# A change to a kernel

A Trainium2 kernel in raw Bass. Each change is traced through the code before it is run; then its result is given, and at the end why.

## The inputs

From the reference program:

~~~python
kernel_name = 'mk_early_fusion_d2_tok_img256_r4_d71518'
~~~

The reference program's inputs, by name, type and shape:

~~~text
x: float32 [16, 3, 128, 128]
txt: float32 [16, 128, 64]
L0_tok_W: float32 [64, 768]
L0_tok_b: float32 [64]
L0_attn_Wq: float32 [512, 64]
L0_attn_Wk: float32 [64, 64]
L0_attn_Wv: float32 [64, 64]
L0_attn_Wo: float32 [64, 512]
L0_ffn_Wg: float32 [64, 8]
L0_ffn_bg: float32 [8]
L0_ffn_W1: float32 [8, 64, 128]
L0_ffn_b1: float32 [8, 128]
L0_ffn_W2: float32 [8, 128, 64]
L0_ffn_b2: float32 [8, 64]
L1_attn_slow_W: float32 [1296, 64]
L1_attn_out_W: float32 [64, 256]
L1_attn_ln_g: float32 [64]
L1_attn_ln_b: float32 [64]
L1_ffn_attention_mask: float32 [8, 1, 1, 1024]
L1_ffn_wr: float32 [64, 1]
L1_ffn_br: float32 [1]
L1_ffn_w1: float32 [64, 256]
L1_ffn_b1: float32 [256]
L1_ffn_w2: float32 [256, 64]
L1_ffn_b2: float32 [64]
~~~

## The kernel

This version passes the check below. Parts that the changes do not touch are left out, as marked.

~~~python
import concourse.bass as bass
from concourse import mybir
from contextlib import ExitStack
F32 = mybir.dt.float32
F32R = mybir.dt.float32r
ALU = mybir.AluOpType
ACT = mybir.ActivationFunctionType
AXL = mybir.AxisListType
IMAGES, CHANNELS, SIDE, PATCH = 16, 3, 128, 16
GRID = SIDE // PATCH
D = 64
SEQ = GRID * GRID + 128
P = 128
TILES = IMAGES * SEQ // P
HEADS = 8
PAIRS = HEADS // 2
EXPERTS, HIDDEN = 8, 128
DH = 32
UNITS = 12
BOTH = 2 * UNITS
ROW = BOTH * DH
FFN_HIDDEN = 256
KEPT = SEQ // 2 - 1
EPS = 1e-5
def token_mixer_kernel(nc, x, txt, tok_W, tok_b, Wq, Wk, Wv, Wo, Wg, bg, W1, b1, W2, b2, slow_W, out_W,
                       ln_g, ln_b, wr, br, w1, fb1, w2, fb2, out):
    ctx = ExitStack()
    with ctx:
        ps = ctx.enter_context(nc.psum_tensor("ps", [P, 8, 512], F32))
        class Place:
            def __init__(self):
                self.stack = ExitStack()
            def __call__(self, name, shape, dtype=F32):
                return self.stack.enter_context(nc.sbuf_tensor(name, shape, dtype))
# ... lines 35 to 38 left out
        ident = sb("ident", [P, P])
        stat = sb("stat", [P, 2, TILES])
        slowT = sb("slowT", [D, HEADS, 162])
        WoutT = sb("WoutT", [P, 2, D])
# ... lines 43 to 105 left out
        fast = Place()
        KK = fast("keys", [P, IMAGES, ROW])[:, :, :]
        UU = fast("values", [P, IMAGES, ROW])[:, :, :]
        prod = fast("prod", [P, IMAGES, ROW])[:, :, :]
        o_tok = prod[:, 0:2, :].rearrange("p a r -> p (a r)").rearrange("p (t d) -> p t d", d=D)
        xT = fast("xT", [D, TILES * P])
        gram = fast("gram", [P, IMAGES, BOTH])
        coef = fast("coef", [P, IMAGES, BOTH])
        QE = fast("QE", [P, UNITS, 2, DH])
        relu_qk = fast("relu_qk", [P, UNITS, 2 * DH])
        exp_qk = fast("exp_qk", [P, UNITS, 2 * DH])
        beta = [fast(f"beta{i}", [P, UNITS, 2]) for i in range(2)]
        top = fast("top", [P, UNITS])
        rk_top = fast("rk_top", [P, UNITS])
        ksum = fast("ksum", [P, BOTH])
        qsum = fast("qsum", [P, BOTH])
        hs = [fast(f"hs{i}", [P, UNITS, DH]) for i in range(2)]
        hsT = fast("hsT", [P, 2, SEQ])
# ... lines 124 to 140 left out
        def sem(name):
            return ctx.enter_context(nc.semaphore(name))
# ... lines 143 to 149 left out
        vec = sem("vec")
# ... lines 151 to 161 left out
        proj_ready, raw_ready, rk_in, rk_exp, pre_used, hs_ready, soft_in, soft_exp, hsT_ready, hsT_evac, mixo_ready, mixo_used = (
            sem(n) for n in ("proj_ready", "raw_ready", "rk_in", "rk_exp", "pre_used", "hs_ready", "soft_in",
                             "soft_exp", "hsT_ready", "hsT_evac", "mixo_ready", "mixo_used"))
        wcol_ready, rank_vec, fup_ready, fgelu_done, fdown_ready, fy_vec, out_ready, stored = (
            sem(n) for n in ("wcol_ready", "rank_vec", "fup_ready", "fgelu_done", "fdown_ready", "fy_vec",
                             "out_ready", "stored"))
        fy_free = sem("fy_free")
        def wait(eng, s, value):
            if not (isinstance(value, int) and value <= 0):
                eng.wait_ge(s, value)
        def in_range(s):
            return not isinstance(s, int) or 0 <= s < IMAGES
        def attention_loop(eng, step):
            for s in range(4):
                step(s, s % 2, s // 2)
            with eng.Fori(2, IMAGES // 2 - 1) as q:
                for e in range(2):
                    step(q * 2 + e, e, q)
            for s in range(IMAGES - 2, IMAGES + 2):
                step(s, s % 2, s // 2)
        class Steps:
            def __init__(self, eng, s):
                self.eng, self.s, self.base, self.n = eng, s, 0, 0
            def then(self, ins):
                ins.then_inc(self.s, 1)
                self.n += 1
                self.eng.wait_ge(self.s, self.base + self.n)
        SLOW_BANKS = (0, 1, 4)
        SCALE = float(D // HEADS) ** -0.5
        def chunk(n):
            return (2 * (n // 3) - n % 3) % 3
        def columns(n, half):
            hd, r = 2 * (n // 3) + half, (n % 3 + half) % 3
            return (8 * r + hd - chunk(n)) // 3
        units = ps[:, 0:6, 0:324].rearrange("p b (s f) -> p b s f", s=2)
        def bs(a):
            return a.rearrange("p (b s) f -> p b s f", s=2)
        def f32(a):
            return a.bitcast(F32)
        block = ctx.enter_context(nc.Block())
        @block.sync
        def _(sp):
# ... lines 204 to 209 left out
            for half in range(2):
                rows_ = slice(D * half, D * half + D)
                sp.dma_start(W1_raw[rows_, :, :], W1.rearrange("e d k -> d e k")).then_inc(ld_moe, 16)
                sp.dma_start(fraw[rows_, FWG:FWG + EXPERTS], Wg).then_inc(ld_moe, 16)
                sp.dma_start(wr_raw[rows_, :], wr).then_inc(ld_moe, 16)
                sp.dma_start(fraw[rows_, FW1:FW1 + FFN_HIDDEN], w1).then_inc(ld_moe, 16)
# ... lines 216 to 223 left out
        def _(pool):
            pool.memset(ident[:, :], 0.0).then_inc(ident_set, 1)
            pool.wait_ge(ident_set, 1)
            pool.affine_select(out=ident[:, :], in_=ident[:, :], compare_op=ALU.not_equal, fill=1.0, base=0,
                               pattern=[[-1, P]], channel_multiplier=1).then_inc(ident_set, 1)
            for c in range(8):
                pool.dma_start(b2rep[8 * c:8 * c + 8, :], b2).then_inc(ld_rep, 16)
            for dst, src in ((bg_sb, bg), (tokb_sb, tok_b), (g_sb, ln_g), (b_sb, ln_b), (br_sb, br), (fb2_sb, fb2)):
                pool.dma_start(dst[:, :], src.partition_broadcast(P)).then_inc(ld_bias, 16)
            pool.wait_ge(ld_rep, 8 * 16)
            pool.tensor_copy(b2blk[:, :, :], b2rep[:, :].unsqueeze(1).to_broadcast([D, 8, D])).then_inc(b2_set, 1)
            pool.wait_ge(b2_set, 1)
            pool.affine_select(out=b2blk[:, :, :], in_=b2blk[:, :, :], compare_op=ALU.is_ge, fill=0.0, base=0,
                               pattern=[[-8, 8], [0, D]], channel_multiplier=1).then_inc(b2_set, 1)
            pool.wait_ge(b2_set, 2)
            pool.affine_select(out=b2blk[:, :, :], in_=b2blk[:, :, :], compare_op=ALU.is_ge, fill=0.0, base=7,
                               pattern=[[8, 8], [0, D]], channel_multiplier=-1).then_inc(b2_set, 1)
            pool.wait_ge(norm_ready, 4)
            masks = Steps(pool, masks_set)
            masks.then(pool.memset(earlier[:, :, :], 1.0))
            for rows_, k, base in ((slice(0, P), 0, 0), (slice(0, D), 1, P), (slice(D, P), 1, 0), (slice(0, P), 2, D)):
# ... lines 245 to 248 left out
        def _(act):
            for half in range(2):
                act.dma_start(Wq_raw[:, :, half, :], Wq.rearrange("(h k) c -> k h c", k=D)).then_inc(ld_attn, 16)
                act.dma_start(Wv_raw[:, half, :], Wv).then_inc(ld_attn, 16)
            act.dma_start(Wk_raw[:, :], Wk).then_inc(ld_attn, 16)
            act.dma_start(Wo_raw[:, :], Wo).then_inc(ld_attn, 16)
# ... lines 255 to 287 left out
            def std(k):
                act.wait_ge(var_ready, k + 1)
                act.activation(stat[:, 1, :], stat[:, 1, :], ACT.Sqrt).then_inc(std_ready, 1)
            def split_xT(k, high):
                for c in range(6):
                    act.wait_ge(tr_ready, 6 * k + c + 1)
                    act.activation(high[:, 512 * c:512 * c + 512], ps[:, c, :], ACT.Copy).then_inc(tr_evac_a, 1)
            std(0)
            split_xT(0, xTH)
            def q_halves(b, e):
                wait(act, score_ready, b * 6 - 6)
                for i in range(PAIRS):
                    act.wait_ge(qp_ready, b * 4 + (i + 1))
                    act.activation(Qs[e][:, 3 * i:3 * i + 3, :, :].rearrange("p r h u -> p h r u"),
                                   ps[:, i % 2, 0:2 * SEQ].rearrange("p (h r u) -> p h r u", h=2, r=3), ACT.Copy)\
                       .then_inc(q_high, 1)
            def exps(b, e):
                wait(act, g_ready, b - 1)
                wait(act, wos_ready, b - 1)
                for m in range(6):
                    act.wait_ge(max_ready, b * 6 + m + 1)
                    for s in range(2):
                        n = 2 * m + s
                        act.activation(probs[e][:, n, :], ps[:, 2 + m % 3, SEQ * s:SEQ * s + SEQ], ACT.Exp,
                                       bias=negmax[e][:, n:n + 1], accum_out=rowsum[e][:, n:n + 1]).then_inc(exp_done, 1)
            def evacuate_g(b, e):
                act.wait_ge(g_ready, b + 1)
                wait(act, mix_ready, b - 1)
                act.activation(Glo[e][:, :, :], ps[:, 6, 0:SEQ], ACT.Copy).then_inc(g_evac, 1)
                act.activation(Ghi[e][:, :, :], ps[0:D, 6, SEQ:2 * SEQ], ACT.Copy).then_inc(g_evac, 1)
            def attention_step(s, e, q):
                if in_range(s + 1):
                    q_halves(s + 1, 1 - e)
                if in_range(s):
                    exps(s, e)
                if in_range(s - 1):
                    evacuate_g(s - 1, 1 - e)
# ... lines 325 to 329 left out
            for c in range(3):
                act.activation(maskT[:, c, :], ps[0:D, 1, P * c:P * c + P], ACT.Copy).then_inc(maskT_evac, 1)
            with act.Fori(0, 6) as ch:
                for e in range(EXPERTS):
                    act.wait_ge(up_ready, ch * 8 + e + 1)
                    act.wait_ge(down_done, ch * 8 + (e - 2 if e >= 4 else 1))
                    act.activation(hid[e % 4], ps[:, e % 2, :], ACT.Gelu, bias=b1T[:, e:e + 1]).then_inc(gelu_done, 1)
            std(2)
            std(3)
            for c in range(0, 6, 2):
                act.wait_ge(tr_ready, 12 + c + 1)
                act.activation(xT[:, 512 * c:512 * c + 512], ps[0:D, c, :], ACT.Copy).then_inc(tr_evac_a, 1)
            def pre(t):
                act.wait_ge(proj_ready, t + 1)
                kt = KK[:, t, :].rearrange("p (u c d) -> p u c d", c=2, d=DH)
                ut = UU[:, t, :].rearrange("p (u f) -> p u f", f=2 * DH)
                act.activation(bs(kt[:, :, 1, :]), units[:, :, :, 64:96], ACT.Copy).then_inc(raw_ready, 1)
                act.activation(bs(ut), units[:, :, :, 96:160], ACT.Copy).then_inc(raw_ready, 1)
                wait(act, pre_used, t)
                act.activation(bs(relu_qk[:, :, :]), units[:, :, :, 0:64], ACT.Relu).then_inc(raw_ready, 1)
                act.activation(bs(exp_qk[:, :, :]), units[:, :, :, 0:64], ACT.Exp).then_inc(raw_ready, 1)
                act.activation(bs(beta[t % 2][:, :, :]), units[:, :, :, 160:162], ACT.Exp, scale=-1.0).then_inc(raw_ready, 1)
            def rk_softmax(t):
                act.wait_ge(rk_in, t + 1)
                kt = KK[:, t, :].rearrange("p (u c d) -> p u c d", c=2, d=DH)[:, :, 1, :]
                act.activation(kt, kt, ACT.Exp).then_inc(rk_exp, 1)
            pre(0)
            rk_softmax(0)
            for t in range(IMAGES):
                if t + 1 < IMAGES:
                    pre(t + 1)
                    act.wait_ge(soft_in, t + 1)
                    act.activation(QE[:, :, 1, :], QE[:, :, 1, :], ACT.Exp).then_inc(soft_exp, 1)
                    rk_softmax(t + 1)
                act.wait_ge(hsT_ready, t + 1)
                wait(act, mixo_ready, t)
                act.activation(hsT[:, :, 0:P], ps[:, 6, 0:2 * P].rearrange("p (c n) -> p c n", c=2), ACT.Copy)\
                   .then_inc(hsT_evac, 1)
                act.activation(hsT[:, :, P:SEQ], ps[:, 6, 2 * P:3 * P].rearrange("p (c n) -> p c n", c=2), ACT.Copy)\
                   .then_inc(hsT_evac, 1)
            std(4)
            split_xT(3, xTH3)
            with act.Fori(0, 3) as c2:
# ... lines 373 to 380 left out
        def _(pe):
            def mm(o, lhsT, rhs, start=True, stop=True):
                return pe.matmul(o, lhsT, rhs, start=start, stop=stop)
            def tr(o, in_):
                k = in_.shape[0]
                return pe.transpose(o, in_, ident[0:k, 0:k])
            def mm_split(o, lhsT, high, low):
                mm(o, lhsT, high, stop=False)
                return mm(o, lhsT, low, start=False)
# ... lines 390 to 428 left out
            def transpose_x(k, src, rows_):
                pe.wait_ge(norm_ready, k + 1)
                for t in range(TILES):
                    last = tr(ps[0:rows_, t // 4, P * (t % 4):P * (t % 4) + P], src[:, t])
                    if t % 4 == 3:
                        last.then_inc(tr_ready, 1)
            transpose_x(0, xn, P)
            pe.wait_ge(tr_evac_v, 6)
            def queries(b, e):
                high, low = (x_[:, bass.ds(b * SEQ, SEQ)].rearrange("c (u r) -> c r u", r=3) for x_ in (xTH, xTL))
                for i in range(PAIRS):
                    wait(pe, qp_evac, b * 4 + (i - 1))
                    mm_split(ps[:, i % 2, 0:SEQ], Nh[:, 2 * i, :], high, low)
                    mm_split(ps[:, i % 2, SEQ:SEQ + P], Nh[:, 2 * i + 1, :], high[:, 1:3, :], low[:, 1:3, :])
                    mm_split(ps[:, i % 2, SEQ + P:2 * SEQ], Nh[:, 2 * i + 1, :], high[:, 0:1, :], low[:, 0:1, :]).then_inc(qp_ready, 1)
            def scores(b, e):
                high, low = (x_[:, bass.ds(b * SEQ, SEQ)].rearrange("c (o j) -> c j o", j=3) for x_ in (xTH, xTL))
                for m in range(6):
                    pe.wait_ge(qp_evac, b * 4 + ((2 * m + 1) // 3 + 1))
                    wait(pe, exp_done, b * 12 + (2 * m - 4))
                    for s in range(2):
                        last = mm_split(ps[:, 2 + m % 3, SEQ * s:SEQ * s + SEQ], Qs[e][:, 2 * m + s, :, :], high, low)
                    last.then_inc(score_ready, 1)
            def values(b):
                wait(pe, v_evac, b * 3)
                mm_split(ps[:, 5, 0:SEQ], WvT[:, :], xTH[:, bass.ds(b * SEQ, SEQ)], xTL[:, bass.ds(b * SEQ, SEQ)]).then_inc(v_ready, 1)
            def mix(b, e):
                pe.wait_ge(g_evac, b * 2 + 2)
                pe.wait_ge(v_evac, b * 3 + 3)
                wait(pe, mix_used, b * 2)
                mm(ps[:, 7, 0:SEQ], Vlo[e][:, :, :], Glo[e][:, :, :], stop=False)
                mm(ps[:, 7, 0:SEQ], Vhi[e][:, :, :], Ghi[e][:, :, :], start=False).then_inc(mix_ready, 1)
# ... lines 461 to 500 left out
            def up(ch, e):
                mm_split(ps[:, e % 2, :], W1s[:, e, :], xTH[:, bass.ds(ch * 512, 512)], xTL[:, bass.ds(ch * 512, 512)])\
                    .then_inc(up_ready, 1)
            def down(ch, e):
                pe.wait_ge(gelu_done, ch * 8 + (e + 1))
                if e == 0:
                    pe.wait_ge(y_used, ch * 4 + 1)
                for s in range(4):
                    last = mm(ps[:, 2 + s, D * e:D * e + D], hid[e % 4][:, P * s:P * s + P], W2_sb[:, e, :])
                last.then_inc(down_done, 1)
            def experts(ch, more):
                for e in range(EXPERTS):
                    down(ch, e)
                    if e + 2 < EXPERTS:
                        up(ch, e + 2)
                    elif more:
                        up(ch + 1, e + 2 - EXPERTS)
# ... lines 518 to 524 left out
            pe.wait_ge(tr_evac_a, 12 + 3)
            pe.wait_ge(tr_evac_v, 12 + 3)
            def project(t):
                wait(pe, raw_ready, 5 * t)
                for b in range(4):
                    mm(ps[:, b, 0:324], xT[:, SEQ * t:SEQ * t + P], slowT[:, 2 * b:2 * b + 2, :])
                for b in range(2):
                    for half in range(2):
                        last = mm(ps[D * half:D * half + D, 4 + b, 0:324], xT[:, SEQ * t + P:SEQ * t + SEQ],
                                  slowT[:, 4 * half + 2 * b:4 * half + 2 * b + 2, :])
                last.then_inc(proj_ready, 1)
            project(0)
            for t in range(IMAGES):
                if t + 1 < IMAGES:
                    project(t + 1)
                pe.wait_ge(hs_ready, t + 1)
                wait(pe, hsT_evac, 2 * t)
                for c in range(3):
                    last = tr(ps[:, 6, P * c:P * c + P], hs[t % 2][:, 4 * c:4 * c + 4, :])
                last.then_inc(hsT_ready, 1)
                pe.wait_ge(hsT_evac, 2 * t + 2)
                wait(pe, mixo_used, 2 * t)
                if t % 2 == 0:
                    parts = ((ps[:, 7, 0:D], 0, P), (ps[0:D, 7, D:2 * D], P, SEQ))
                else:
                    parts = ((ps[D:P, 7, 0:D], 0, D), (ps[:, 7, D:2 * D], D, SEQ))
                for o, c0, c1 in parts:
                    for c in range(2):
                        last = mm(o, hsT[:, c, c0:c1], WoutT[:, c, :], start=(c == 0), stop=(c == 1))
                last.then_inc(mixo_ready, 1)
            transpose_x(3, xn, P)
            pe.wait_ge(tr_evac_v, 15 + 6)
            pe.wait_ge(ld_ffn, 16)
            for c in range(6):
# ... lines 559 to 562 left out
            def fup(ch, e):
                for a in range(2):
                    mm_split(ps[:, 2 * e + a, :], fsplit[:, FW1 + P * a:FW1 + P * a + P], xTH3[:, bass.ds(ch * 512, 512)],
                             xTL3[:, bass.ds(ch * 512, 512)]).then_inc(fup_ready, 1)
            def fdown(ch, e, c2):
                pe.wait_ge(fgelu_done, ch * 2 + 2)
                pe.wait_ge(fy_free, c2 * 2 + 1)
                for s in range(4):
                    for a in range(2):
                        last = mm(ps[:, 4 + e, D * s:D * s + D], fhid[e][:, a, P * s:P * s + P], w2_sb[:, a, :],
                                  start=(a == 0), stop=(a == 1))
                last.then_inc(fdown_ready, 1)
# ... lines 575 to 583 left out
        def _(dve):
# ... lines 585 to 608 left out
            def spread(a):
                return a.unsqueeze(2).to_broadcast([P, TILES, D])
            def layer_norm(k, src, dst, cen, sq):
                st.then(dve.tensor_reduce(stat[:, 0, :], src, axis=AXL.X, op=ALU.add))
                st.then(dve.tensor_scalar(stat[:, 0, :], stat[:, 0, :], 1.0 / D, None, ALU.mult))
                st.then(dve.tensor_tensor(cen, src, spread(stat[:, 0, :]), ALU.subtract))
                st.then(dve.tensor_tensor(sq, cen, cen, ALU.mult))
                st.then(dve.tensor_reduce(stat[:, 1, :], sq, axis=AXL.X, op=ALU.add))
                dve.tensor_scalar(stat[:, 1, :], stat[:, 1, :], 1.0 / D, EPS, ALU.mult, ALU.add).then_inc(var_ready, 1)
                dve.wait_ge(std_ready, k + 1)
                st.then(dve.reciprocal(stat[:, 0, :], stat[:, 1, :]))
                scale = spread(stat[:, 0, :])
                for i in range(2 if len(dst.shape) == 4 else 1):
                    st.then(dve.tensor_tensor(dst[:, :, i, :] if len(dst.shape) == 4 else dst, cen, scale, ALU.mult))
            def split_xT(k, seen, high, low):
                for c in range(6):
                    dve.wait_ge(tr_evac_a, seen + c + 1)
                    dve.tensor_tensor(low[:, 512 * c:512 * c + 512], ps[:, c, :], f32(high[:, 512 * c:512 * c + 512]),
                                      ALU.subtract).then_inc(tr_evac_v, 1)
# ... lines 628 to 630 left out
            def q_halves(b, e):
                for i in range(PAIRS):
                    dve.wait_ge(q_high, b * 4 + (i + 1))
                    to = Qs[e][lo, 3 * i:3 * i + 3, :, :].rearrange("p r h u -> p h r u")
                    dve.tensor_tensor(to, ps[lo, i % 2, 0:2 * SEQ].rearrange("p (h r u) -> p h r u", h=2, r=3), f32(to),
                                      ALU.subtract).then_inc(qp_evac, 1)
            def maxima(b, e):
                wait(dve, exp_done, b * 12 - 12)
                for m in range(6):
                    dve.wait_ge(score_ready, b * 6 + m + 1)
                    dve.tensor_reduce(negmax[e][:, 2 * m:2 * m + 2],
                                      ps[:, 2 + m % 3, 0:2 * SEQ].rearrange("p (h s) -> p h s", h=2), axis=AXL.X,
                                      op=ALU.max, negate=True).then_inc(max_ready, 1)
            def evacuate_v(b, e):
                dve.wait_ge(v_ready, b + 1)
                wait(dve, mix_ready, b - 1)
                for dst, p0, c in ((Vlo[e][0:D, :, :], 0, 0), (Vlo[e][D:P, :, :], D, 1), (Vhi[e][:, :, :], 0, 2)):
                    dve.tensor_copy(dst, ps[p0:p0 + D, 5, D * c:D * c + D].unsqueeze(1).to_broadcast([D, 2, D])).then_inc(v_evac, 1)
            def scale_weights(b, e):
                dve.wait_ge(exp_done, b * 12 + 12)
                wait(dve, wos_ready, b)
                dve.reciprocal(rinv[:, :], rowsum[e][:, :]).then_inc(rinv_set, 1)
                dve.wait_ge(rinv_set, b + 1)
                wait(dve, g_ready, b - 1)
                dve.tensor_tensor(WoS[e][:, :, :], WoT[:, :, :], rinv[:, :].unsqueeze(2).to_broadcast([P, 12, D]), ALU.mult)\
                   .then_inc(wos_ready, 1)
            def residual(b, q, e):
                dve.wait_ge(mix_ready, b + 1)
                own, other = slice(D * e, D * e + D), slice(D - D * e, P - D * e)
                o = ps[:, 7, 0:SEQ].rearrange("p (j d) -> p j d", j=3)
                a = h[own, bass.ds(q * 3 + e, 2), :]
                dve.tensor_tensor(a, a, o[own, 0:3:2, :], ALU.add).then_inc(mix_used, 1)
                a = h[other, bass.ds(q * 3 + 2 * e, 1), :]
                dve.tensor_tensor(a, a, o[other, 1:2, :], ALU.add).then_inc(mix_used, 1)
            def attention_step(s, e, q):
                if in_range(s + 1):
                    q_halves(s + 1, 1 - e)
                if in_range(s):
                    maxima(s, e)
                if in_range(s - 2):
                    residual(s - 2, q - 1, e)
                if in_range(s - 1):
                    scale_weights(s - 1, 1 - e)
                    evacuate_v(s - 1, 1 - e)
# ... lines 675 to 725 left out
            for c in range(1, 6, 2):
                dve.wait_ge(tr_ready, 12 + c + 1)
                dve.tensor_copy(xT[:, 512 * c:512 * c + 512], ps[0:D, c, :]).then_inc(tr_evac_v, 1)
            dve.wait_ge(tr_evac_v, 12 + 3)
            dve.memset(gram[:, :, :], 1.0).then_inc(vec, 1)
            st.n += 1
            st.then(dve.memset(QE[:, :, :, :], 1.0))
            def over_time(a, n):
                return a.unsqueeze(1).to_broadcast([P, n, a.shape[1]])
            def over_width(a):
                return a.unsqueeze(3).to_broadcast([P, a.shape[1], BOTH, DH])
            def pre(t):
                dve.wait_ge(raw_ready, 5 * t + 1)
                kt = KK[:, t, :].rearrange("p (u c d) -> p u c d", c=2, d=DH)
                ut = UU[:, t, :].rearrange("p (r d) -> p r d", d=DH)
                rk, bt = kt[:, :, 1, :], beta[t % 2]
                st.then(dve.tensor_reduce(rk_top[:, :], rk, axis=AXL.X, op=ALU.max))
                dve.tensor_tensor(rk, rk, rk_top[:, :].unsqueeze(2).to_broadcast([P, UNITS, DH]), ALU.subtract).then_inc(rk_in, 1)
                dve.wait_ge(raw_ready, 5 * t + 5)
                st.then(dve.tensor_scalar(bt[:, :, :], bt[:, :, :], 1.0, None, ALU.add))
                st.then(dve.reciprocal(bt[:, :, :], bt[:, :, :]))
                st.then(dve.tensor_tensor(ut, ut, bt[:, :, :].rearrange("p u c -> p (u c)").unsqueeze(2)
                                          .to_broadcast([P, BOTH, DH]), ALU.mult))
                for dst, c in ((QE[:, :, 0, :], 0), (kt[:, :, 0, :], 1)):
                    st.then(dve.scalar_tensor_tensor(out=dst, in0=exp_qk[:, :, DH * c:DH * c + DH], scalar=1.0,
                                                     in1=relu_qk[:, :, DH * c:DH * c + DH], op0=ALU.min, op1=ALU.add))
                dve.sem_inc(pre_used, 1)
            def update(t):
                dve.wait_ge(rk_exp, t + 1)
                kt = KK[:, t, :].rearrange("p (r d) -> p r d", d=DH)
                st.then(dve.tensor_reduce(ksum[:, :], kt, axis=AXL.X, op=ALU.add))
                st.then(dve.reciprocal(ksum[:, :], ksum[:, :]))
                st.then(dve.tensor_tensor(kt, kt, ksum[:, :].unsqueeze(2).to_broadcast([P, BOTH, DH]), ALU.mult))
                if t:
                    pt = prod[:, 0:t, :]
                    st.then(dve.tensor_tensor(pt, KK[:, 0:t, :], over_time(KK[:, t, :], t), ALU.mult))
                    gt = gram[:, 0:t, :]
                    st.then(dve.tensor_reduce(gt, pt.rearrange("p t (r d) -> p t r d", d=DH), axis=AXL.X, op=ALU.add))
                    st.then(dve.scalar_tensor_tensor(out=gt, in0=gt, scalar=-1.0,
                                                     in1=over_time(beta[t % 2][:, :, :].rearrange("p u c -> p (u c)"), t),
                                                     op0=ALU.mult, op1=ALU.mult))
                    pt = prod[:, 0:t + 1, :]
                    st.then(dve.tensor_tensor(pt.rearrange("p t (r d) -> p t r d", d=DH),
                                              UU[:, 0:t + 1, :].rearrange("p t (r d) -> p t r d", d=DH),
                                              over_width(gram[:, 0:t + 1, :]), ALU.mult))
                    st.then(dve.tensor_reduce(UU[:, t, :], pt.rearrange("p t r -> p r t"), axis=AXL.X, op=ALU.add))
            def read(t):
                if t:
                    dve.wait_ge(soft_exp, t)
                qe = QE[:, :, :, :].rearrange("p u c d -> p (u c) d")
                st.then(dve.tensor_reduce(qsum[:, :], qe, axis=AXL.X, op=ALU.add))
                st.then(dve.reciprocal(qsum[:, :], qsum[:, :]))
                pt = prod[:, 0:t + 1, :]
                st.then(dve.tensor_tensor(pt, KK[:, 0:t + 1, :], over_time(QE[:, :, :, :].rearrange("p u c d -> p (u c d)"), t + 1),
                                          ALU.mult))
                ct = coef[:, 0:t + 1, :]
                st.then(dve.tensor_reduce(ct, pt.rearrange("p t (r d) -> p t r d", d=DH), axis=AXL.X, op=ALU.add))
                st.then(dve.tensor_tensor(ct, ct, over_time(qsum[:, :], t + 1), ALU.mult))
                st.then(dve.tensor_tensor(pt.rearrange("p t (r d) -> p t r d", d=DH),
                                          UU[:, 0:t + 1, :].rearrange("p t (r d) -> p t r d", d=DH), over_width(ct), ALU.mult))
                wait(dve, hsT_ready, t - 1)
                dve.tensor_reduce(hs[t % 2][:, :, :], pt.rearrange("p t (u c d) -> p u d t c", c=2, d=DH), axis=AXL.XY,
                                  op=ALU.add).then_inc(hs_ready, 1)
                dve.wait_ge(hs_ready, t + 1)
            def soft(t):
                st.then(dve.tensor_reduce(top[:, :], hs[t % 2][:, :, :], axis=AXL.X, op=ALU.max))
                dve.tensor_tensor(QE[:, :, 1, :], hs[t % 2][:, :, :], top[:, :].unsqueeze(2).to_broadcast([P, UNITS, DH]),
                                  ALU.subtract).then_inc(soft_in, 1)
            def add_out(t):
                dve.wait_ge(mixo_ready, t + 1)
                q, e = t // 2, t % 2
                if e == 0:
                    parts = ((slice(0, P), 3 * q, 0), (slice(0, D), 3 * q + 1, D))
                else:
                    parts = ((slice(D, P), 3 * q + 1, 0), (slice(0, P), 3 * q + 2, D))
                for s, tile, c in parts:
                    dve.tensor_tensor(h[s, tile, :], h[s, tile, :], ps[s, 7, c:c + D], ALU.add).then_inc(mixo_used, 1)
            pre(0)
            update(0)
            for t in range(IMAGES):
                read(t)
                if t + 1 < IMAGES:
                    soft(t)
                    pre(t + 1)
                    update(t + 1)
                add_out(t)
            dve.wait_ge(mixo_used, 2 * IMAGES)
            layer_norm(4, h[:, :, :], xn[:, :, :, :], cen3, sq3)
            dve.sem_inc(norm_ready, 1)
            st.then(dve.tensor_tensor(h[:, :, :], h[:, :, :], x1, ALU.add))
            split_xT(3, 15, xTH3, xTL3)
            for c in range(6):
                dve.wait_ge(wcol_ready, c + 1)
                dve.tensor_scalar(wcols[:, 512 * c:512 * c + 512], ps[:, c, :], br_sb[:, 0:1], None, ALU.add).then_inc(rank_vec, 1)
            dve.wait_ge(rank_vec, 6)
            dve.wait_ge(masks_set, 5)
# ... lines 822 to 851 left out
_INS = ['x', 'txt', 'L0_tok_W', 'L0_tok_b', 'L0_attn_Wq', 'L0_attn_Wk', 'L0_attn_Wv', 'L0_attn_Wo', 'L0_ffn_Wg',
        'L0_ffn_bg', 'L0_ffn_W1', 'L0_ffn_b1', 'L0_ffn_W2', 'L0_ffn_b2', 'L1_attn_slow_W', 'L1_attn_out_W',
        'L1_attn_ln_g', 'L1_attn_ln_b', 'L1_ffn_wr', 'L1_ffn_br', 'L1_ffn_w1', 'L1_ffn_b1', 'L1_ffn_w2', 'L1_ffn_b2']
def kernel(**inputs):
# ... lines 856 to 861 left out
    for name in _INS:
        a = _np.ascontiguousarray(inputs[name])
        arrays[f"in_{name}_dram"] = a
        args.append(nc.dram_tensor(f"in_{name}_dram", a.shape, _mybir.dt.from_np(a.dtype), kind="ExternalInput").ap())
    result = nc.dram_tensor("out_0_dram", (IMAGES, SEQ, D), F32, kind="ExternalOutput").ap()
# ... lines 867 to 870 left out
~~~

## The check

Each version is built for the chip and then run in the instruction-level simulator with its race detector on. The run must end, and the outputs must be finite and agree with the reference within bounds. A version can fail by a data race, a semaphore race, a deadlock, NaN or inf, wrong values, a read of memory that it has not written, or a refusal by the build. The simulator fills memory that was never written with NaN and refuses most reads of bytes that still belong to an earlier tile.

## Change 1, to the kernel above

~~~diff
--- before.py
+++ after.py
@@ -107,10 +107,11 @@
         KK = fast("keys", [P, IMAGES, ROW])[:, :, :]
         UU = fast("values", [P, IMAGES, ROW])[:, :, :]
         prod = fast("prod", [P, IMAGES, ROW])[:, :, :]
+        GRAM_ROWS = [prod[:, 3 * i:3 * i + 3, :] for i in range(2)]
+        SUM_ROWS = [prod[:, 6 + 2 * i:8 + 2 * i, :] for i in range(3)]
+        COEF_ROWS = prod[:, 12:16, :]
         o_tok = prod[:, 0:2, :].rearrange("p a r -> p (a r)").rearrange("p (t d) -> p t d", d=D)
         xT = fast("xT", [D, TILES * P])
-        gram = fast("gram", [P, IMAGES, BOTH])
-        coef = fast("coef", [P, IMAGES, BOTH])
         QE = fast("QE", [P, UNITS, 2, DH])
         relu_qk = fast("relu_qk", [P, UNITS, 2 * DH])
         exp_qk = fast("exp_qk", [P, UNITS, 2 * DH])
@@ -162,6 +163,8 @@
         proj_ready, raw_ready, rk_in, rk_exp, pre_used, hs_ready, soft_in, soft_exp, hsT_ready, hsT_evac, mixo_ready, mixo_used = (
             sem(n) for n in ("proj_ready", "raw_ready", "rk_in", "rk_exp", "pre_used", "hs_ready", "soft_in",
                              "soft_exp", "hsT_ready", "hsT_evac", "mixo_ready", "mixo_used"))
+        keys_ready, gram_prod, gram_used, prod_ready, summed, u_sum, u_evac = (
+            sem(n) for n in ("keys_ready", "gram_prod", "gram_used", "prod_ready", "summed", "u_sum", "u_evac"))
         wcol_ready, rank_vec, fup_ready, fgelu_done, fdown_ready, fy_vec, out_ready, stored = (
             sem(n) for n in ("wcol_ready", "rank_vec", "fup_ready", "fgelu_done", "fdown_ready", "fy_vec",
                              "out_ready", "stored"))
@@ -193,9 +196,23 @@
         def columns(n, half):
             hd, r = 2 * (n // 3) + half, (n % 3 + half) % 3
             return (8 * r + hd - chunk(n)) // 3
-        units = ps[:, 0:6, 0:324].rearrange("p b (s f) -> p b s f", s=2)
-        def bs(a):
-            return a.rearrange("p (b s) f -> p b s f", s=2)
+        FEATURES = 5 * DH + 2
+        units = ps[:, 0:2, 0:3 * FEATURES].rearrange("p b (s f) -> p b s f", s=3)
+        gram = ps[:, 2, 0:IMAGES * BOTH].rearrange("p (t r) -> p t r", r=BOTH)
+        coef = ps[:, 3, 0:IMAGES * BOTH].rearrange("p (t r) -> p t r", r=BOTH)
+        HALF_ROW = ROW // 2
+        U_BANK, HS_BANK, OUT_BANK = 4, 6, 7
+        def bs(a, i):
+            return a[:, 6 * i:6 * i + 6, :].rearrange("p (b s) f -> p b s f", s=3)
+        def sum_chunks(n):
+            return (n + 1) // 2
+        def gram_chunks(n):
+            return (n + 2) // 3
+        def sums_before(t, reading):
+            n = sum(sum_chunks(i) + sum_chunks(i + 1) for i in range(t))
+            return n + sum_chunks(t) if reading else n
+        def grams_before(t):
+            return sum(gram_chunks(i) for i in range(1, t))
         def f32(a):
             return a.bitcast(F32)
         block = ctx.enter_context(nc.Block())
@@ -238,6 +255,13 @@
             pool.wait_ge(b2_set, 2)
             pool.affine_select(out=b2blk[:, :, :], in_=b2blk[:, :, :], compare_op=ALU.is_ge, fill=0.0, base=7,
                                pattern=[[8, 8], [0, D]], channel_multiplier=-1).then_inc(b2_set, 1)
+            for t in range(1, IMAGES):
+                pool.wait_ge(keys_ready, t + 1)
+                for c in range(gram_chunks(t)):
+                    m, n = grams_before(t) + c, min(3, t - 3 * c)
+                    wait(pool, gram_used, m - 1)
+                    pool.tensor_tensor(GRAM_ROWS[m % 2][:, 0:n, :], KK[:, 3 * c:3 * c + n, :],
+                                       KK[:, t, :].unsqueeze(1).to_broadcast([P, n, ROW]), ALU.mult).then_inc(gram_prod, 1)
             pool.wait_ge(norm_ready, 4)
             masks = Steps(pool, masks_set)
             masks.then(pool.memset(earlier[:, :, :], 1.0))
@@ -340,33 +364,48 @@
                 act.wait_ge(tr_ready, 12 + c + 1)
                 act.activation(xT[:, 512 * c:512 * c + 512], ps[0:D, c, :], ACT.Copy).then_inc(tr_evac_a, 1)
             def pre(t):
-                act.wait_ge(proj_ready, t + 1)
-                kt = KK[:, t, :].rearrange("p (u c d) -> p u c d", c=2, d=DH)
+                kt = KK[:, t, :].rearrange("p (u c d) -> p u c d", c=2, d=DH)[:, :, 1, :]
                 ut = UU[:, t, :].rearrange("p (u f) -> p u f", f=2 * DH)
-                act.activation(bs(kt[:, :, 1, :]), units[:, :, :, 64:96], ACT.Copy).then_inc(raw_ready, 1)
-                act.activation(bs(ut), units[:, :, :, 96:160], ACT.Copy).then_inc(raw_ready, 1)
-                wait(act, pre_used, t)
-                act.activation(bs(relu_qk[:, :, :]), units[:, :, :, 0:64], ACT.Relu).then_inc(raw_ready, 1)
-                act.activation(bs(exp_qk[:, :, :]), units[:, :, :, 0:64], ACT.Exp).then_inc(raw_ready, 1)
-                act.activation(bs(beta[t % 2][:, :, :]), units[:, :, :, 160:162], ACT.Exp, scale=-1.0).then_inc(raw_ready, 1)
+                for i in range(2):
+                    act.wait_ge(proj_ready, 2 * t + i + 1)
+                    act.activation(bs(kt, i), units[:, :, :, 64:96], ACT.Copy).then_inc(raw_ready, 1)
+                    act.activation(bs(ut, i), units[:, :, :, 96:160], ACT.Copy).then_inc(raw_ready, 1)
+                    wait(act, pre_used, t)
+                    act.activation(bs(relu_qk[:, :, :], i), units[:, :, :, 0:64], ACT.Relu).then_inc(raw_ready, 1)
+                    act.activation(bs(exp_qk[:, :, :], i), units[:, :, :, 0:64], ACT.Exp).then_inc(raw_ready, 1)
+                    act.activation(bs(beta[t % 2][:, :, :], i), units[:, :, :, 160:162], ACT.Exp, scale=-1.0).then_inc(raw_ready, 1)
             def rk_softmax(t):
                 act.wait_ge(rk_in, t + 1)
                 kt = KK[:, t, :].rearrange("p (u c d) -> p u c d", c=2, d=DH)[:, :, 1, :]
                 act.activation(kt, kt, ACT.Exp).then_inc(rk_exp, 1)
+            def transposed_state(t):
+                act.wait_ge(hsT_ready, t + 1)
+                wait(act, mixo_ready, t)
+                act.activation(hsT[:, :, 0:P], ps[:, OUT_BANK, 0:2 * P].rearrange("p (c n) -> p c n", c=2), ACT.Copy)\
+                   .then_inc(hsT_evac, 1)
+                act.activation(hsT[:, :, P:SEQ], ps[:, OUT_BANK, 2 * P:3 * P].rearrange("p (c n) -> p c n", c=2), ACT.Copy)\
+                   .then_inc(hsT_evac, 1)
             pre(0)
             rk_softmax(0)
+            pre(1)
             for t in range(IMAGES):
+                if t:
+                    act.wait_ge(soft_in, t)
+                    act.activation(QE[:, :, 1, :], QE[:, :, 1, :], ACT.Exp).then_inc(soft_exp, 1)
                 if t + 1 < IMAGES:
-                    pre(t + 1)
-                    act.wait_ge(soft_in, t + 1)
-                    act.activation(QE[:, :, 1, :], QE[:, :, 1, :], ACT.Exp).then_inc(soft_exp, 1)
                     rk_softmax(t + 1)
-                act.wait_ge(hsT_ready, t + 1)
-                wait(act, mixo_ready, t)
-                act.activation(hsT[:, :, 0:P], ps[:, 6, 0:2 * P].rearrange("p (c n) -> p c n", c=2), ACT.Copy)\
-                   .then_inc(hsT_evac, 1)
-                act.activation(hsT[:, :, P:SEQ], ps[:, 6, 2 * P:3 * P].rearrange("p (c n) -> p c n", c=2), ACT.Copy)\
-                   .then_inc(hsT_evac, 1)
+                if t:
+                    act.wait_ge(u_sum, t)
+                    act.activation(UU[:, t, :].rearrange("p (b r) -> p b r", b=2), ps[:, U_BANK:U_BANK + 2, 0:HALF_ROW],
+                                   ACT.Copy).then_inc(u_evac, 1)
+                    transposed_state(t - 1)
+                if t + 2 < IMAGES:
+                    pre(t + 2)
+                act.wait_ge(summed, sums_before(t + 1, False))
+                wait(act, hsT_ready, t - 1)
+                act.activation(hs[t % 2][:, :, :], ps[:, HS_BANK, 0:HALF_ROW].rearrange("p (u d) -> p u d", d=DH), ACT.Copy)\
+                   .then_inc(hs_ready, 1)
+            transposed_state(IMAGES - 1)
             std(4)
             split_xT(3, xTH3)
             with act.Fori(0, 3) as c2:
@@ -525,33 +564,71 @@
             pe.wait_ge(tr_evac_a, 12 + 3)
             pe.wait_ge(tr_evac_v, 12 + 3)
             def project(t):
-                wait(pe, raw_ready, 5 * t)
-                for b in range(4):
-                    mm(ps[:, b, 0:324], xT[:, SEQ * t:SEQ * t + P], slowT[:, 2 * b:2 * b + 2, :])
+                wait(pe, raw_ready, 10 * t)
+                here, there = xT[:, SEQ * t:SEQ * t + P], xT[:, SEQ * t + P:SEQ * t + SEQ]
                 for b in range(2):
-                    for half in range(2):
-                        last = mm(ps[D * half:D * half + D, 4 + b, 0:324], xT[:, SEQ * t + P:SEQ * t + SEQ],
-                                  slowT[:, 4 * half + 2 * b:4 * half + 2 * b + 2, :])
+                    last = mm(ps[:, b, 0:3 * FEATURES], here, slowT[:, 3 * b:3 * b + 3, :])
                 last.then_inc(proj_ready, 1)
-            project(0)
-            for t in range(IMAGES):
-                if t + 1 < IMAGES:
-                    project(t + 1)
+                pe.wait_ge(raw_ready, 10 * t + 5)
+                mm(ps[:, 0, 0:2 * FEATURES], here, slowT[:, 6:8, :])
+                for half in range(2):
+                    rows_, hd = slice(D * half, D * half + D), 4 * half
+                    mm(ps[rows_, 0, 2 * FEATURES:3 * FEATURES], there, slowT[:, hd, :])
+                    last = mm(ps[rows_, 1, 0:3 * FEATURES], there, slowT[:, hd + 1:hd + 4, :])
+                last.then_inc(proj_ready, 1)
+            def sum_update(t):
+                wait(pe, u_evac, t - 1)
+                for c in range(sum_chunks(t)):
+                    m = sums_before(t, False) + c
+                    pe.wait_ge(prod_ready, m + 1)
+                    for i in range(min(2, t - 2 * c)):
+                        for half in range(2):
+                            last = mm(ps[:, U_BANK + half, 0:HALF_ROW], ident[:, :],
+                                      SUM_ROWS[m % 3][:, i, HALF_ROW * half:HALF_ROW * half + HALF_ROW],
+                                      start=(c == 0 and i == 0), stop=False)
+                    last.then_inc(summed, 1)
+                for half in range(2):
+                    last = mm(ps[:, U_BANK + half, 0:HALF_ROW], ident[:, :],
+                              UU[:, t, HALF_ROW * half:HALF_ROW * half + HALF_ROW], start=False)
+                last.then_inc(u_sum, 1)
+            def sum_reading(t):
+                wait(pe, hs_ready, t)
+                for c in range(sum_chunks(t + 1)):
+                    m = sums_before(t, True) + c
+                    pe.wait_ge(prod_ready, m + 1)
+                    n = min(2, t + 1 - 2 * c)
+                    for i in range(n):
+                        row = SUM_ROWS[m % 3][:, i, :].rearrange("p (u c d) -> p c u d", c=2, d=DH)
+                        for memory in range(2):
+                            last = mm(ps[:, HS_BANK, 0:HALF_ROW], ident[:, :], row[:, memory, :, :],
+                                      start=(c == 0 and i == 0 and memory == 0), stop=(2 * c + i == t and memory == 1))
+                    last.then_inc(summed, 1)
+            def output_rows(t):
                 pe.wait_ge(hs_ready, t + 1)
-                wait(pe, hsT_evac, 2 * t)
+                wait(pe, mixo_used, 2 * t)
                 for c in range(3):
-                    last = tr(ps[:, 6, P * c:P * c + P], hs[t % 2][:, 4 * c:4 * c + 4, :])
+                    last = tr(ps[:, OUT_BANK, P * c:P * c + P], hs[t % 2][:, 4 * c:4 * c + 4, :])
                 last.then_inc(hsT_ready, 1)
                 pe.wait_ge(hsT_evac, 2 * t + 2)
-                wait(pe, mixo_used, 2 * t)
+                o = ps[:, OUT_BANK, 3 * P:4 * P]
                 if t % 2 == 0:
-                    parts = ((ps[:, 7, 0:D], 0, P), (ps[0:D, 7, D:2 * D], P, SEQ))
+                    parts = ((o[:, 0:D], 0, P), (o[0:D, D:2 * D], P, SEQ))
                 else:
-                    parts = ((ps[D:P, 7, 0:D], 0, D), (ps[:, 7, D:2 * D], D, SEQ))
-                for o, c0, c1 in parts:
+                    parts = ((o[D:P, 0:D], 0, D), (o[:, D:2 * D], D, SEQ))
+                for o_, c0, c1 in parts:
                     for c in range(2):
-                        last = mm(o, hsT[:, c, c0:c1], WoutT[:, c, :], start=(c == 0), stop=(c == 1))
+                        last = mm(o_, hsT[:, c, c0:c1], WoutT[:, c, :], start=(c == 0), stop=(c == 1))
                 last.then_inc(mixo_ready, 1)
+            project(0)
+            project(1)
+            for t in range(IMAGES):
+                if t:
+                    sum_update(t)
+                    output_rows(t - 1)
+                if t + 2 < IMAGES:
+                    project(t + 2)
+                sum_reading(t)
+            output_rows(IMAGES - 1)
             transpose_x(3, xn, P)
             pe.wait_ge(tr_evac_v, 15 + 6)
             pe.wait_ge(ld_ffn, 16)
@@ -727,66 +804,58 @@
                 dve.wait_ge(tr_ready, 12 + c + 1)
                 dve.tensor_copy(xT[:, 512 * c:512 * c + 512], ps[0:D, c, :]).then_inc(tr_evac_v, 1)
             dve.wait_ge(tr_evac_v, 12 + 3)
-            dve.memset(gram[:, :, :], 1.0).then_inc(vec, 1)
-            st.n += 1
             st.then(dve.memset(QE[:, :, :, :], 1.0))
             def over_time(a, n):
                 return a.unsqueeze(1).to_broadcast([P, n, a.shape[1]])
             def over_width(a):
                 return a.unsqueeze(3).to_broadcast([P, a.shape[1], BOTH, DH])
-            def pre(t):
-                dve.wait_ge(raw_ready, 5 * t + 1)
+            def keys_in(t):
+                dve.wait_ge(raw_ready, 10 * t + 6)
                 kt = KK[:, t, :].rearrange("p (u c d) -> p u c d", c=2, d=DH)
                 ut = UU[:, t, :].rearrange("p (r d) -> p r d", d=DH)
                 rk, bt = kt[:, :, 1, :], beta[t % 2]
                 st.then(dve.tensor_reduce(rk_top[:, :], rk, axis=AXL.X, op=ALU.max))
                 dve.tensor_tensor(rk, rk, rk_top[:, :].unsqueeze(2).to_broadcast([P, UNITS, DH]), ALU.subtract).then_inc(rk_in, 1)
-                dve.wait_ge(raw_ready, 5 * t + 5)
+                dve.wait_ge(raw_ready, 10 * t + 10)
                 st.then(dve.tensor_scalar(bt[:, :, :], bt[:, :, :], 1.0, None, ALU.add))
                 st.then(dve.reciprocal(bt[:, :, :], bt[:, :, :]))
                 st.then(dve.tensor_tensor(ut, ut, bt[:, :, :].rearrange("p u c -> p (u c)").unsqueeze(2)
                                           .to_broadcast([P, BOTH, DH]), ALU.mult))
-                for dst, c in ((QE[:, :, 0, :], 0), (kt[:, :, 0, :], 1)):
-                    st.then(dve.scalar_tensor_tensor(out=dst, in0=exp_qk[:, :, DH * c:DH * c + DH], scalar=1.0,
-                                                     in1=relu_qk[:, :, DH * c:DH * c + DH], op0=ALU.min, op1=ALU.add))
+                st.then(dve.scalar_tensor_tensor(out=kt[:, :, 0, :], in0=exp_qk[:, :, DH:2 * DH], scalar=1.0,
+                                                 in1=relu_qk[:, :, DH:2 * DH], op0=ALU.min, op1=ALU.add))
+            def query(t):
+                st.then(dve.scalar_tensor_tensor(out=QE[:, :, 0, :], in0=exp_qk[:, :, 0:DH], scalar=1.0,
+                                                 in1=relu_qk[:, :, 0:DH], op0=ALU.min, op1=ALU.add))
                 dve.sem_inc(pre_used, 1)
-            def update(t):
+            def keys(t):
                 dve.wait_ge(rk_exp, t + 1)
                 kt = KK[:, t, :].rearrange("p (r d) -> p r d", d=DH)
                 st.then(dve.tensor_reduce(ksum[:, :], kt, axis=AXL.X, op=ALU.add))
                 st.then(dve.reciprocal(ksum[:, :], ksum[:, :]))
-                st.then(dve.tensor_tensor(kt, kt, ksum[:, :].unsqueeze(2).to_broadcast([P, BOTH, DH]), ALU.mult))
-                if t:
-                    pt = prod[:, 0:t, :]
-                    st.then(dve.tensor_tensor(pt, KK[:, 0:t, :], over_time(KK[:, t, :], t), ALU.mult))
-                    gt = gram[:, 0:t, :]
-                    st.then(dve.tensor_reduce(gt, pt.rearrange("p t (r d) -> p t r d", d=DH), axis=AXL.X, op=ALU.add))
-                    st.then(dve.scalar_tensor_tensor(out=gt, in0=gt, scalar=-1.0,
-                                                     in1=over_time(beta[t % 2][:, :, :].rearrange("p u c -> p (u c)"), t),
-                                                     op0=ALU.mult, op1=ALU.mult))
-                    pt = prod[:, 0:t + 1, :]
-                    st.then(dve.tensor_tensor(pt.rearrange("p t (r d) -> p t r d", d=DH),
-                                              UU[:, 0:t + 1, :].rearrange("p t (r d) -> p t r d", d=DH),
-                                              over_width(gram[:, 0:t + 1, :]), ALU.mult))
-                    st.then(dve.tensor_reduce(UU[:, t, :], pt.rearrange("p t r -> p r t"), axis=AXL.X, op=ALU.add))
-            def read(t):
-                if t:
-                    dve.wait_ge(soft_exp, t)
-                qe = QE[:, :, :, :].rearrange("p u c d -> p (u c) d")
-                st.then(dve.tensor_reduce(qsum[:, :], qe, axis=AXL.X, op=ALU.add))
-                st.then(dve.reciprocal(qsum[:, :], qsum[:, :]))
-                pt = prod[:, 0:t + 1, :]
-                st.then(dve.tensor_tensor(pt, KK[:, 0:t + 1, :], over_time(QE[:, :, :, :].rearrange("p u c d -> p (u c d)"), t + 1),
-                                          ALU.mult))
-                ct = coef[:, 0:t + 1, :]
-                st.then(dve.tensor_reduce(ct, pt.rearrange("p t (r d) -> p t r d", d=DH), axis=AXL.X, op=ALU.add))
-                st.then(dve.tensor_tensor(ct, ct, over_time(qsum[:, :], t + 1), ALU.mult))
-                st.then(dve.tensor_tensor(pt.rearrange("p t (r d) -> p t r d", d=DH),
-                                          UU[:, 0:t + 1, :].rearrange("p t (r d) -> p t r d", d=DH), over_width(ct), ALU.mult))
-                wait(dve, hsT_ready, t - 1)
-                dve.tensor_reduce(hs[t % 2][:, :, :], pt.rearrange("p t (u c d) -> p u d t c", c=2, d=DH), axis=AXL.XY,
-                                  op=ALU.add).then_inc(hs_ready, 1)
-                dve.wait_ge(hs_ready, t + 1)
+                dve.tensor_tensor(kt, kt, ksum[:, :].unsqueeze(2).to_broadcast([P, BOTH, DH]), ALU.mult).then_inc(keys_ready, 1)
+                dve.wait_ge(keys_ready, t + 1)
+            def by_width(a):
+                return a.rearrange("p t (r d) -> p t r d", d=DH)
+            def gram_sums(t, c):
+                m, n = grams_before(t) + c, min(3, t - 3 * c)
+                dve.wait_ge(gram_prod, m + 1)
+                dve.tensor_reduce(gram[:, 3 * c:3 * c + n, :], by_width(GRAM_ROWS[m % 2][:, 0:n, :]), axis=AXL.X, op=ALU.add)\
+                   .then_inc(gram_used, 1)
+            def scale_gram(t):
+                dve.wait_ge(gram_used, grams_before(t + 1))
+                gt = gram[:, 0:t, :]
+                st.then(dve.scalar_tensor_tensor(out=gt, in0=gt, scalar=-1.0,
+                                                 in1=over_time(beta[t % 2][:, :, :].rearrange("p u c -> p (u c)"), t),
+                                                 op0=ALU.mult, op1=ALU.mult))
+            def weigh_values(m, first, n, weights):
+                wait(dve, summed, m - 2)
+                dve.tensor_tensor(by_width(SUM_ROWS[m % 3][:, 0:n, :]), by_width(UU[:, first:first + n, :]),
+                                  over_width(weights[:, first:first + n, :]), ALU.mult).then_inc(prod_ready, 1)
+            def coef_sums(t, c):
+                n = min(4, t + 1 - 4 * c)
+                st.then(dve.tensor_tensor(COEF_ROWS[:, 0:n, :], KK[:, 4 * c:4 * c + n, :],
+                                          over_time(QE[:, :, :, :].rearrange("p u c d -> p (u c d)"), n), ALU.mult))
+                st.then(dve.tensor_reduce(coef[:, 4 * c:4 * c + n, :], by_width(COEF_ROWS[:, 0:n, :]), axis=AXL.X, op=ALU.add))
             def soft(t):
                 st.then(dve.tensor_reduce(top[:, :], hs[t % 2][:, :, :], axis=AXL.X, op=ALU.max))
                 dve.tensor_tensor(QE[:, :, 1, :], hs[t % 2][:, :, :], top[:, :].unsqueeze(2).to_broadcast([P, UNITS, DH]),
@@ -799,16 +868,49 @@
                 else:
                     parts = ((slice(D, P), 3 * q + 1, 0), (slice(0, P), 3 * q + 2, D))
                 for s, tile, c in parts:
-                    dve.tensor_tensor(h[s, tile, :], h[s, tile, :], ps[s, 7, c:c + D], ALU.add).then_inc(mixo_used, 1)
-            pre(0)
-            update(0)
+                    dve.tensor_tensor(h[s, tile, :], h[s, tile, :], ps[s, OUT_BANK, 3 * P + c:3 * P + c + D], ALU.add)\
+                       .then_inc(mixo_used, 1)
+            keys_in(0)
+            query(0)
+            keys(0)
             for t in range(IMAGES):
-                read(t)
-                if t + 1 < IMAGES:
-                    soft(t)
-                    pre(t + 1)
-                    update(t + 1)
-                add_out(t)
+                more = t + 1 < IMAGES
+                if t:
+                    soft(t - 1)
+                    for c in range(sum_chunks(t)):
+                        weigh_values(sums_before(t, False) + c, 2 * c, min(2, t - 2 * c), gram)
+                if t:
+                    dve.wait_ge(soft_exp, t)
+                st.then(dve.tensor_reduce(qsum[:, :], QE[:, :, :, :].rearrange("p u c d -> p (u c) d"), axis=AXL.X, op=ALU.add))
+                st.then(dve.reciprocal(qsum[:, :], qsum[:, :]))
+                if more:
+                    keys_in(t + 1)
+                done = 0
+                for c in range((t + 4) // 4):
+                    coef_sums(t, c)
+                    if c == 0 and more:
+                        keys(t + 1)
+                    elif more and done < gram_chunks(t + 1):
+                        gram_sums(t + 1, done)
+                        done += 1
+                if more:
+                    query(t + 1)
+                ct = coef[:, 0:t + 1, :]
+                st.then(dve.tensor_tensor(ct, ct, over_time(qsum[:, :], t + 1), ALU.mult))
+                for c in range(sum_chunks(t + 1)):
+                    if 2 * c + 2 > t:
+                        wait(dve, u_evac, t)
+                    weigh_values(sums_before(t, True) + c, 2 * c, min(2, t + 1 - 2 * c), coef)
+                    if more and c % 2 == 0 and done < gram_chunks(t + 1):
+                        gram_sums(t + 1, done)
+                        done += 1
+                if more:
+                    for c in range(done, gram_chunks(t + 1)):
+                        gram_sums(t + 1, c)
+                    scale_gram(t + 1)
+                if t:
+                    add_out(t - 1)
+            add_out(IMAGES - 1)
             dve.wait_ge(mixo_used, 2 * IMAGES)
             layer_norm(4, h[:, :, :], xn[:, :, :, :], cen3, sq3)
             dve.sem_inc(norm_ready, 1)
~~~

### Trace

1. The hunks in order.
 - Allocation: `gram` and `coef` leave SBUF. `prod` is cut into `GRAM_ROWS` (rows 0-5), `SUM_ROWS` (6-11) and `COEF_ROWS` (12-15).
 - Semaphores: `keys_ready, gram_prod, gram_used, prod_ready, summed, u_sum, u_evac` are added.
 - Views: `units` is now banks 0-1, three units per bank. `gram` is bank 2, `coef` bank 3, U banks 4-5, HS bank 6, OUT bank 7. Chunk counters are added.
 - GpSimd: key products into `GRAM_ROWS`.
 - ScalarE: `pre` in two passes, evacuation of U, and the write of `hs`.
 - TensorE: `project` in two passes, identity-matmul sums, `output_rows`.
 - VectorE: `pre/update/read` become `keys_in/query/keys/gram_sums/scale_gram/weigh_values/coef_sums`, and the main loop is reordered.

2. Shapes. `FEATURES` is 162, so three units take 486 columns of 512. `gram` takes 16*24 = 384 columns, and `HALF_ROW` is 384. OUT uses 0:384 for transposes and 384:512 for results. Each matmul stays in one bank. Pass 0 holds heads 0-5. Pass 1 holds heads 6, 7, then heads 4*half to 4*half+3 for the other 64 tokens. That is the former unit order 0-11, so `bs(a, i)` with units 6i to 6i+5 matches. SBUF shrinks.

3. Do the two projection passes overwrite unread data? Pass 1 of image t waits `raw_ready, 10 * t + 5`, after the five ScalarE reads of pass 0. The next image waits 10 more in all. For t=0 the values are 0 and 5, for t=1 10 and 15, for t=15 150 and 155. ScalarE waits `proj_ready` 2t+1 and 2t+2. VectorE waits 10t+6 for both key halves and 10t+10 for the rest. Closed.

4. Are `relu_qk` and `beta` overwritten early? `pre(t)` waits `pre_used, t`, raised after `query(t-1)`. The last reader of `beta[t % 2]` from image t-2 is `scale_gram(t-2)`, at the end of trip t-3, before `query(t-1)` in trip t-2. Closed.

5. GpSimd products. Product m waits `gram_used, m - 1`, so reduction m-2 is over before its slot is rewritten. `gram_chunks` gives 1 for t=1 to 3, 3 for t=7, 5 for t=15. VectorE waits `gram_prod, m + 1`. The KK rows are final: `keys_ready` is attached to the normalising multiply. Both operands are SBUF, so the Trainium skill's PSUM page rule that GpSimd cannot touch PSUM is kept. The later wait for `norm_ready, 4` is met only after the mixing loop, so the new placement makes no cycle.

6. `SUM_ROWS`, three slots. `wait(dve, summed, m - 2)` means product m-3 has been summed. Update chunks of image t precede its reading chunks on both VectorE and TensorE. `sums_before` gives reading index 0 for t=0, update 1 and reading 2 for t=1, agreeing on both sides.

7. U banks. `sum_update(t)` waits `u_evac, t - 1`, starts each bank once at c=0, i=0, and adds the scaled `UU[:, t]` last. ScalarE waits `u_sum, t` before rewriting that row. The reading chunk that holds row t waits `u_evac, t`. At t=0 this is skipped and row 0 comes from VectorE itself. Closed.

8. Two-input VectorE operations: `gram` or `coef` in PSUM always meets `UU`, `beta` or `qsum` in SBUF. That is at most one PSUM tensor input. The old even-bank transposes in bank 2 are read by ScalarE before TensorE's `tr_evac_a` wait, and the chain proj_ready, raw_ready orders VectorE's first write. Closed.

9. `hs` has a new writer. Formerly VectorE wrote it in `read(t)` and the next line was `dve.wait_ge(hs_ready, t + 1)`. Now ScalarE writes it: `act.activation(hs[t % 2][:, :, :], ps[:, HS_BANK, ...], ACT.Copy).then_inc(hs_ready, 1)`. Before the write it waits `summed` and `hsT_ready, t - 1`. TensorE's transposes wait `hs_ready, t + 1`, so that reader is covered.

10. The other reader is VectorE's `soft`, unchanged: `st.then(dve.tensor_reduce(top[:, :], hs[t % 2][:, :, :], ...))`. The loop now calls it as `soft(t - 1)` at the top of trip t. Does anything order it after ScalarE's copy? The removed `read` took the `hs_ready` wait with it. Neither the new loop nor `soft` has another.

11. Could another wait imply it? Run trip 0 on VectorE: `qsum`, `keys_in(1)`, `coef_sums(0, 0)`, `keys(1)`, `query(1)`, scaling of `ct`, then `weigh_values(0, 0, 1, coef)`, which raises `prod_ready`. Then `gram_sums(1, 0)` waits `gram_prod, 1`, raised by GpSimd, and `scale_gram(1)` waits `gram_used, 1`. `add_out` is skipped at t=0. Trip 1 begins with `soft(0)`, reading `hs[0]`. None of these waits needs `summed` 1 or ScalarE's copy. Meanwhile the copy needs `prod_ready` 1, the identity matmuls, `summed` 1, and stands behind `pre(2)` in ScalarE's stream.

12. A later trip might hide it. Before `soft(4)` in trip 5, the most advanced `hs` dependency is `add_out(3)` at the end of trip 4, waiting `mixo_ready, 4`. That comes from `output_rows(3)`, which waits `hs_ready, 4`, the write of `hs` for image 3. Image 4 needs `hs_ready` 5. The `u_evac, 4` wait in trip 4 concerns the earlier update, and ScalarE raises it before that image's `hs` copy. The final `soft(14)` in trip 15 has the same gap.

13. Correction to a possible objection: the `soft_in` and `soft_exp` waits order ScalarE's exponent after `soft`, and ScalarE's next trip after that. It does not hold `soft` back. The overview page of the Trainium skill says engines run in parallel and synchronise only through semaphores, so the read and write of `hs[0]` are unordered.

14. Remaining places. `QE[:, :, 1, :]` is rewritten by `soft(t-1)` after the previous `coef_sums`, on the same engine behind `st` waits. OUT bank: `output_rows(t)` waits `mixo_used, 2 * t`, and `transposed_state` waits `hsT_ready`. VectorE's add waits `mixo_ready`. No cycle appears: `soft` waits on no other engine, and trip 15's tail skips every `more` branch.

15. Weighing: the only fault is the lost `hs_ready` wait. It leaves VectorE's read of `hs` racing ScalarE's write in every trip from 1. Stale, possibly never-written bytes and wrong values are consequences of the same gap. The unordered pair exists on every schedule, and the race detector is on, so a data race is forecast first.

Verdict before the run: it fails with a data race (chance of passing: 3 in 100).

### Result

The version read memory that it had not written, or went out of bounds.

~~~text
RuntimeError: Attempt to read data for sbuf tensor hs0 (id: 92) accessed memory that's uninitialized
~~~

## Trying a fix

Steps 9 to 12 found this fault. The message names hs0, the buffer that `soft(0)` reduces at the top of trip 1, before ScalarE's copy has written it. VectorE needs `hs_ready` 1 there. A wait inside `soft` covers both of its instructions and every later image.

~~~diff
--- before.py
+++ after.py
@@ -858,4 +858,5 @@
                 st.then(dve.tensor_reduce(coef[:, 4 * c:4 * c + n, :], by_width(COEF_ROWS[:, 0:n, :]), axis=AXL.X, op=ALU.add))
             def soft(t):
+                dve.wait_ge(hs_ready, t + 1)
                 st.then(dve.tensor_reduce(top[:, :], hs[t % 2][:, :, :], axis=AXL.X, op=ALU.max))
                 dve.tensor_tensor(QE[:, :, 1, :], hs[t % 2][:, :, :], top[:, :].unsqueeze(2).to_broadcast([P, UNITS, DH]),
~~~

`soft(t - 1)` now waits for `hs_ready` t, which ScalarE's copy of image t-1 raises. That copy needs `summed`, the previous exponent and `pre(t + 1)`, all fed by VectorE work of trip t-1 or earlier, `query(t)` included. So the wait closes no cycle. ScalarE's next write of the same buffer is already behind `soft_in`. The remaining risk is a second fault in the PSUM sums or left-out lines that the early stop hid. Chance of passing: 87 in 100.

The patched version passed the check.

The run confirms that this one wait is enough for the check, with no second fault behind it; the patched version was not run on a chip. The patch cures the fault: VectorE waits for the copy of the image it reads, and no longer. The change stays whole. What it gives up is an overlap: the update's `weigh_values` calls, which read no `hs`, now stand behind the copy too.

## Why change 1 failed

The deciding rule is from the Trainium skill's overview page: engines run in parallel and synchronise only through semaphores. Before the change VectorE wrote the state itself inside `read`, and the wait that followed its own write protected `soft` as well. That an unwritten read fails a version is from the check. By the overview's rule a chip could also be harmed: `soft` could take stale bytes into `QE`. Not run on a chip.

The trace in hindsight. Steps 9 to 13 found the cause; step 15 went wrong in ranking. It called unwritten bytes a consequence and put the race first because "the unordered pair exists on every schedule". It assumed the detector would speak before the memory check.

The printed check lists a read of unwritten memory as a failure of its own. `soft(0)` is VectorE's first read of its buffer, and the first write trails `pre(2)` and the identity sums. Step 11 had most of these facts and should have asked whether the first read can precede the first write. Which of the two checks reports first is otherwise not printed.

Step 12's "same gap" stands for `soft(4)` and `soft(14)`; there the bytes would be old, not unwritten, while `soft(1)` in trip 2 could still meet an unwritten `hs1`. The wait in the patched version covers all of these calls.

To carry over. When a buffer's writer moves to another engine, check that every remaining reader is ordered after the new writer, by a wait of its own or by a chain of waits; if the first read can precede the first write, weigh an unwritten read above a race.
